# A change to a kernel

A Trainium2 kernel in raw Bass. Each change is traced through the code before it is run; then its result is given, and at the end why.

## The inputs

The reference program's inputs, by name, type and shape:

~~~text
x: float32 [3125, 64]
src: int32 [53125]
dst: int32 [53125]
edge_attr_16: float32 [53125, 16]
L0_gnn_W1: float32 [64, 64]
L0_gnn_b1: float32 [64]
L0_gnn_W2: float32 [64, 64]
L0_gnn_b2: float32 [64]
L0_gnn_gamma: float32 [64]
L0_gnn_beta: float32 [64]
L1_gnn_W1: float32 [64, 256]
L1_gnn_b1: float32 [256]
L1_gnn_W2: float32 [256, 256]
L1_gnn_b2: float32 [256]
L1_gnn_W3: float32 [256, 64]
L1_gnn_b3: float32 [64]
L2_gnn_enc_W: float32 [64, 64]
L2_gnn_enc_b: float32 [64]
L2_gnn_msg_W1: float32 [3, 144, 64]
L2_gnn_msg_b1: float32 [3, 64]
L2_gnn_msg_W2: float32 [3, 64, 64]
L2_gnn_msg_b2: float32 [3, 64]
L2_gnn_gru_Wih: float32 [3, 64, 192]
L2_gnn_gru_Whh: float32 [3, 64, 192]
L2_gnn_gru_bih: float32 [3, 192]
L2_gnn_gru_bhh: float32 [3, 192]
L2_gnn_ro_W1: float32 [64, 64]
L2_gnn_ro_b1: float32 [64]
L2_gnn_ro_W2: float32 [64, 64]
L2_gnn_ro_b2: float32 [64]
L3_gnn_W1: float32 [64, 64]
L3_gnn_a_src1: float32 [64]
L3_gnn_a_dst1: float32 [64]
L3_gnn_b1: float32 [64]
L3_gnn_W2: float32 [64, 64]
L3_gnn_a_src2: float32 [64]
L3_gnn_a_dst2: float32 [64]
L3_gnn_b2: float32 [64]
~~~

## The kernel

This version passes the check below. Parts that the changes do not touch are left out, as marked.

~~~python
from contextlib import ExitStack
import concourse.bass as bass
from concourse import mybir
F32 = mybir.dt.float32
I32 = mybir.dt.int32
ALU = mybir.AluOpType
ACT = mybir.ActivationFunctionType
AX = mybir.AxisListType
P = 128
N, E, D = 3125, 53125, 64
NT = -(-N // P)
NP = NT * P
L = -(-E // P)
COLS, SLOTS = 8, 2
L = -(-L // (COLS * SLOTS)) * COLS * SLOTS
EP = P * L
NG = L // COLS
TRIPS = NG // SLOTS
COUNT_FROM = 6
COUNT_TO = COUNT_FROM + -(-NT // 2)
NTP = -(-NT // 2) * 2
W = D + 1
WG = D + 2
HID = 256
EF = 16
CH = 512
NC = -(-NP // CH)
BN_EPS = LN_EPS = 1e-5
SLOPE = 0.2
BIG = 1e30
NLAYER = 3
ZERO_W = L * D // TRIPS
ZERO_STORES = TRIPS + 3
PARTS = 4
LP = L // PARTS
UNROLL = 5
SKIP = 1 << 20
NORM = [("std", "A"), ("norm", "V")]
PHASES = {
# ... lines 40 to 53 left out
UNFILLED = ("std", "norm", "tanh", "state", "gself", "gexp")
def is_filled(name):
    return not any(u in name for u in UNFILLED)
def wave(phase):
    names = [name for name, _ in PHASES[phase]]
    return [(names[k], step - k) for step in range(NC + len(names) - 1) for k in reversed(range(len(names)))
            if 0 <= step - k < NC]
ORDER = [item for phase in PHASES for item in wave(phase)]
WHO = {name: who for stages in PHASES.values() for name, who in stages}
# ... lines 63 to 66 left out
        FILLED_AT[_name, _c] = _count["P"]
    _count[WHO[_name]] += 1
    DONE_AT[_name, _c] = _count[WHO[_name]]
def tiles(c):
    return range(c * CH // P, min(NT, (c + 1) * CH // P))
def cols(c):
    return slice(c * CH, min(NP, (c + 1) * CH))
class Chain:
    def __init__(self, eng, sem):
        self.eng, self.sem, self.n, self.base = eng, sem, 0, None
    def value(self):
        return self.n if self.base is None else self.base + self.n
    def link(self, ins):
        ins.then_inc(self.sem, 1)
        self.n += 1
        self.eng.wait_ge(self.sem, self.value())
    def loop(self, i, per_trip):
        self.start, self.per_trip = self.n, per_trip
        self.base, self.n = i * per_trip, self.start
    def end(self, trips):
        assert self.n == self.start + self.per_trip, self.n - self.start
        self.base, self.n = None, self.start + trips * self.per_trip
def build(nc, a, out):
    with ExitStack() as ctx:
        ctx.enter_context(nc.allow_non_contiguous_dma(reason="a few columns of one value per partition"))
        def sb(name, shape, dt=F32):
            return ctx.enter_context(nc.sbuf_tensor(name, shape, dt))
        def sem(name):
            return ctx.enter_context(nc.semaphore(name))
        def dram(name, shape, dt=F32):
            return nc.dram_tensor(name, shape, dt, kind="Internal").ap()
# ... lines 98 to 100 left out
        q_at_start = dram("q_at_start", (EP, D))
# ... lines 102 to 105 left out
        big = sb("big", [P, L * WG])
        FM = [big[:, k * NP:(k + 1) * NP] for k in range(8)]
# ... lines 108 to 111 left out
        same = sb("same", [P, L])
# ... lines 113 to 119 left out
        xN = sb("xN", [P, NT, D])
        yN = sb("yN", [P, NT, W])
        gN = sb("gN", [P, NT, WG])
        ringG = sb("ringG", [P, SLOTS, COLS * WG])
        ringQ = sb("ringQ", [P, SLOTS, COLS * D])
        ringE = sb("ringE", [EF, SLOTS, COLS * P])
        idx_s = sb("idx_s", [P, SLOTS, COLS], I32)
# ... lines 127 to 133 left out
        node_f = sb("node_f", [P, NTP])
# ... lines 135 to 137 left out
        first = sb("first", [P, NT])
# ... lines 139 to 169 left out
        w_e = sb("w_e", [EF, NLAYER, D])
# ... lines 171 to 176 left out
        ro1, ro2, c_ro = sb("ro1", [P, D]), sb("ro2", [D, D]), sb("c_ro", [D, 2])
        gw = sb("gw", [D, 2, D])
        g_src, g_dst, g_b = sb("g_src", [P, 2, D]), sb("g_dst", [P, 2, D]), sb("g_b", [P, 2, D])
        ps = ctx.enter_context(nc.psum_tensor("ps", [P, 8, 512], F32))
        src_in, edges_in, x_in, weights_in = sem("src_in"), sem("edges_in"), sem("x_in"), sem("weights_in")
        consts_made = sem("consts_made")
        zero_made, zeros_out = sem("zero_made"), sem("zeros_out")
# ... lines 184 to 189 left out
        pens_ready, pens_turned = sem("pens_ready"), sem("pens_turned")
        filled, done_a, done_v = sem("filled"), sem("done_a"), sem("done_v")
        vchain = sem("vchain")
        staged = sem("staged")
        turn, turn_a = sem("turn"), sem("turn_a")
        gathered = [sem(f"gathered{s}") for s in range(SLOTS)]
        slot_open = [sem(f"slot_open{s}") for s in range(SLOTS)]
        q_in = [sem(f"q_in{s}") for s in range(SLOTS)]
        ef_in = [sem(f"ef_in{s}") for s in range(SLOTS)]
        edge_product = sem("edge_product")
        edge_summed = sem("edge_summed")
        summed = sem("summed")
# ... lines 202 to 205 left out
        q_scattered, q_row_in, q_row_out = sem("q_scattered"), sem("q_row_in"), sem("q_row_out")
# ... lines 207 to 213 left out
        def done(name, c):
            return (done_a if WHO[name] == "A" else done_v), DONE_AT[name, c]
        src_d, dst_d, x_d, ef_d = a["src"], a["dst"], a["x"], a["edge_attr_16"]
        FILL = lambda name, c: (filled, FILLED_AT[name, c])
        STATE = FM[1][D:P]
        pq = FM[6].rearrange("p (t d) -> p t d", t=NT)
        edge_rows = big[:, 3 * NP:3 * NP + NTP * L].bitcast(I32)
        def chunk_of(table, c):
            return table.rearrange("(t p) d -> p t d", p=P)[:, tiles(c).start:tiles(c).stop]
        def chunk(x, c, width=D):
            return x[:, tiles(c).start:tiles(c).stop, 0:width]
# ... lines 225 to 274 left out
            def store_sums(k, start, end):
                with sp.Fori(start, end) as i:
                    for s in range(SLOTS):
                        sp.wait_ge(summed, i * SLOTS + k * NG + s + 1)
                        sp.dma_start(sums_g[:, bass.ds((i * SLOTS + s) * COLS * D, COLS * D)],
                                     ringG[:, s, 0:COLS * D]).then_inc(slot_open[s], 16)
# ... lines 281 to 325 left out
        def _(pool):
            def made(ins, n):
                ins.then_inc(consts_made, 1)
                pool.wait_ge(consts_made, n)
# ... lines 330 to 336 left out
            def gather(out_ap, table, index):
                return pool.indirect_dma_start(out=out_ap, out_offset=None, in_=table,
                                               in_offset=bass.IndirectOffsetOnAxis(ap=index, axis=0))
            def scatter(table, index, in_ap):
                return pool.indirect_dma_start(out=table, out_offset=bass.IndirectOffsetOnAxis(ap=index, axis=0),
                                               in_=in_ap, in_offset=None, bounds_check=EP - 1, oob_is_err=False)
            def gather_pass(k, width, start=0, end=TRIPS):
                table = x_d if k == 0 else tab[k][:, :]
                if k:
                    pool.wait_ge(table_out, 16 * NC * k)
                with pool.Fori(start, end) as i:
                    for s in range(SLOTS):
                        pool.wait_ge(staged, i * SLOTS + k * NG + s + 1)
                        pool.sem_inc(turn, 1)
                        for u in range(COLS):
                            gather(ringG[:, s, u * width:(u + 1) * width], table,
                                   idx_s[:, s, u:u + 1]).then_inc(gathered[s], 16)
            def gather_sums(k):
                if k < 5:
                    for s in range(SLOTS):
                        pool.wait_ge(slot_open[s], 16 * ((k + 1) * TRIPS + 1))
                else:
                    pool.wait_ge(weighted_out, 16 * PARTS * (k - 4))
                source, width = (sums, D) if k < 5 else (sums_w, WG)
                for c in range(NC):
                    for t in tiles(c):
                        gather(gN[:, t, 0:width], source[:, :], end_i[:, t:t + 1]).then_inc(sums_in[c], 16)
# ... lines 364 to 399 left out
        def _(act):
            def stage_indices(k, i, s):
                act.wait_ge(slot_open[s], (i + (k * TRIPS + 1)) * 16)
                act.sem_inc(turn_a, 1)
                nc.scalar.copy(idx_s[:, s, :], src_i[:, bass.ds((i * SLOTS + s) * COLS, COLS)]).then_inc(staged, 1)
            def load_edges(l, i, s):
                act.wait_ge(edge_summed, i * SLOTS + l * NG + s + 1)
                act.dma_start(ringQ[:, s, :], q_g[:, bass.ds((i * SLOTS + s) * COLS * D, COLS * D)]
                              ).then_inc(q_in[s], 16)
                act.dma_start(ringE[:, s, :], ef_d[:, bass.ds((i * SLOTS + s) * COLS * P, COLS * P)]
                              ).then_inc(ef_in[s], 16)
            def drain(out_ap, in_ap, fn, bias=0.0):
                return nc.scalar.activation(out_ap, in_ap, fn, bias=bias)
            def run_wave(phase, work):
                for name, c in wave(phase):
                    if WHO[name] == "A":
                        if is_filled(name):
                            act.wait_ge(*FILL(name, c))
                        work[name](c, cols(c)).then_inc(done_a, 1)
            def bank(c, lo=0, hi=D):
                n = cols(c)
                return ps[lo:hi, c, 0:n.stop - n.start]
            def turn_to(array, rows=D):
                return lambda c, n: drain(array[0:rows, n], bank(c, 0, rows), ACT.Copy)
            def std(prev):
                def go(c, n):
                    act.wait_ge(*done(prev, c))
                    t = tiles(c)
                    return drain(rstd[:, t.start:t.stop], stat[:, t.start:t.stop], ACT.Sqrt)
                return go
            for s in range(SLOTS):
                act.sem_inc(slot_open[s], 16)
            act.sem_inc(edge_summed, SLOTS)
            act.wait_ge(src_in, 16)
            for s in range(SLOTS):
                stage_indices(0, 0, s)
            act.wait_ge(zero_made, 1)
            act.dma_start(ad_g, FM[0][:, 0:2 * L]).then_inc(zeros_out, 16)
            act.dma_start(sums[EP:EP + 1, :], FM[0][0:1, 0:D]).then_inc(zeros_out, 16)
            act.dma_start(sums_w[EP:EP + 1, :], FM[0][0:1, 0:WG]).then_inc(zeros_out, 16)
            act.dma_start(q_g[:, 0:ZERO_W], FM[0][:, 0:ZERO_W]).then_inc(zeros_out, 16)
            with act.Fori(1, TRIPS) as i:
# ... lines 442 to 446 left out
            run_wave("gin0", {
                "l0_T": turn_to(FM[0]),
                "l0_w1": lambda c, n: drain(FM[1][0:D, n], bank(c), ACT.Relu, c0[:, 0:1]),
                "l0_w2": lambda c, n: drain(FM[2][0:D, n], bank(c), ACT.Identity, c0[:, 1:2])})
            act.wait_ge(bn_scale_ready, 1)
            nc.scalar.activation(bn[:, 3:4], bn[:, 2:3], ACT.Sqrt).then_inc(bn_done, 1)
            act.wait_ge(bn_scale_ready, 2)
            nc.scalar.activation(FM[1][0:D, :], FM[2][0:D, :], ACT.Relu, bias=c0[:, 3:4],
                                 scale=bn[:, 5:6]).then_inc(bn_done, 1)
            run_wave("gin0_end", {"l0_std": std("l0_back")})
            with act.Fori(0, TRIPS) as i:
                for s in range(SLOTS):
                    stage_indices(1, i, s)
            run_wave("gin1", {
                "l1_T": turn_to(FM[0]),
                "l1_w1a": lambda c, n: drain(FM[1][:, n], bank(c, 0, P), ACT.Relu, c1[:, 0:1]),
# ... lines 463 to 467 left out
                "l2_T": turn_to(FM[0]),
                "enc": lambda c, n: drain(STATE[:, n], bank(c, D, P), ACT.Identity, enc_b[D:P])})
            for l in range(NLAYER):
                for s in range(SLOTS):
                    stage_indices(2 + l, 0, s)
                act.wait_ge(q_row_out, 16 * (l + 1))
                for s in range(SLOTS):
                    load_edges(l, 0, s)
                with act.Fori(1, TRIPS) as i:
                    for s in range(SLOTS):
                        stage_indices(2 + l, i, s)
                        load_edges(l, i, s)
                def gates(c, n, l=l):
                    drain(FM[4][D:P, n], bank(c), ACT.Sigmoid, b_z[0:D, l, 0:1])
                    return drain(FM[3][D:P, n], bank(c, D, P), ACT.Sigmoid, b_r[D:P, l, 0:1])
                def new_value(c, n, l=l):
                    act.wait_ge(*done(f"cell{l}", c))
                    return drain(FM[5][D:P, n], FM[5][D:P, n], ACT.Tanh, b_n[D:P, l, 0:1])
                run_wave(f"gru{l}", {
# ... lines 487 to 489 left out
                    "ro2": lambda c, n: drain(FM[3][0:D, n], bank(c), ACT.Identity, c_ro[:, 1:2]),
                    "l2_std": std("l2_back"), "gT0": turn_to(FM[0])})
            for l in range(2):
                with act.Fori(0, TRIPS) as i:
                    for s in range(SLOTS):
                        stage_indices(5 + l, i, s)
                act.wait_ge(gap_ready, l + 1)
                nc.scalar.activation(wgt[:], wgt[:], ACT.Exp).then_inc(weights_ready, 1)
                def self_weight(c, n, l=l):
                    act.wait_ge(*done(f"gself{l}", c))
                    t = tiles(c)
                    return drain(self_w[:, t.start:t.stop], self_w[:, t.start:t.stop], ACT.Exp)
                run_wave(f"gat{l}", {f"gexp{l}": self_weight, "gT1": turn_to(FM[0]), "l3_std": std("gcarry1")})
        @block.vector
        def _(v):
            chain = Chain(v, vchain)
            link = chain.link
            def wide(value, width=D):
                return value.unsqueeze(2).to_broadcast([P, value.shape[1], width])
            def leaky(out_ap, in_ap):
                return v.scalar_tensor_tensor(out_ap, in_ap, SLOPE, in_ap, ALU.mult, ALU.max)
            def banked(c, width=D):
                return ps[:, c, :].rearrange("p (t d) -> p t d", d=P)[:, 0:len(tiles(c)), 0:width]
            def run_wave(phase, work):
                for name, c in wave(phase):
                    if WHO[name] == "V":
                        work[name](c).then_inc(done_v, 1)
                        v.wait_ge(*done(name, c))
            v.memset(FM[0], 0.0).then_inc(zero_made, 1)
            link(v.memset(carry[:], 0.0))
            link(v.memset(carry_q[:], 0.0))
            v.wait_ge(edges_in, 5 * 16)
            link(v.tensor_copy(dst_f[:], dst_i[:]))
            link(v.memset(same[:, 0:1], 0.0))
            link(v.tensor_tensor(same[:, 1:L], dst_f[:, 1:L], dst_f[:, 0:L - 1], ALU.is_equal))
            v.wait_ge(consts_made, 6)
            link(v.tensor_copy(FM[2], FM[1].bitcast(I32)))
            v.tensor_scalar(spans[:], FM[2], dst_f[:, 0:1], None, ALU.is_gt).then_inc(rows_before, 1)
            link(v.tensor_copy(node_f[:], node_i[:]))
            link(v.tensor_copy(tail[:], tail_i[:]))
# ... lines 530 to 535 left out
            v.wait_ge(counts_ready, 1)
            link(v.tensor_scalar(edge_row[:, 0:NT], ps[:, 7, 0:NT], -1.0, 0.0, ALU.add, ALU.max))
            v.tensor_copy(edge_row_i[:], edge_row[:]).then_inc(edge_rows_ready, 1)
            def sum_columns(s, i, rows):
                for u in range(COLS):
                    now = rows[:, u * D:(u + 1) * D]
                    prev = carry[:] if u == 0 else rows[:, (u - 1) * D:u * D]
                    link(v.scalar_tensor_tensor(now, prev, same[:, bass.ds((i * SLOTS + s) * COLS + u, 1)], now,
                                                ALU.mult, ALU.add))
            def sum_group(k, s, i):
                rows = ringG[:, s, 0:COLS * D]
                sum_columns(s, i, rows)
                v.tensor_copy(carry[:], rows[:, (COLS - 1) * D:]).then_inc(summed, 1)
                v.wait_ge(summed, i * SLOTS + k * NG + s + 1)
            def sum_pass(k, start=0, end=TRIPS, counting=False):
                with v.Fori(start, end) as i:
                    chain.loop(i - start, SLOTS * (COLS + 2 * counting))
                    for s in range(SLOTS):
                        v.wait_ge(gathered[s], (i + (k * TRIPS + 1)) * 16 * COLS)
                        sum_group(k, s, i)
                        if counting:
                            t = (i - start) * SLOTS + s
                            link(v.tensor_scalar(logit[:], edge_rows[:, bass.ds(t * L, L)], 1.0, None, ALU.mult))
                            link(v.tensor_scalar(wgt[:], logit[:], node_f[:, bass.ds(t, 1)], 0.0, ALU.is_lt, ALU.add,
                                                 accum_out=count[:, bass.ds(t, 1)]))
                    chain.end(end - start)
            def message_pass(k, l):
                with v.Fori(0, TRIPS) as i:
                    chain.loop(i, SLOTS * (2 * COLS + 3))
                    for s in range(SLOTS):
                        v.wait_ge(q_in[s], (i + (l * TRIPS + 1)) * 16)
                        q, rows = ringQ[:, s, :], ringG[:, s, 0:COLS * D]
                        for u in range(COLS):
                            now = q[:, u * D:(u + 1) * D]
                            prev = carry_q[:] if u == 0 else q[:, (u - 1) * D:u * D]
                            link(v.scalar_tensor_tensor(now, prev, same[:, bass.ds((i * SLOTS + s) * COLS + u, 1)],
                                                        now, ALU.mult, ALU.add))
                        link(v.tensor_copy(carry_q[:], q[:, (COLS - 1) * D:]))
                        v.wait_ge(edge_product, i * SLOTS + l * NG + s + 1)
                        link(v.tensor_tensor(q, ps[:, 6 + s, :], q, ALU.add))
                        v.wait_ge(gathered[s], (i + (k * TRIPS + 1)) * 16 * COLS)
                        v.tensor_tensor(rows, rows, q, ALU.add).then_inc(edge_summed, 1)
                        v.wait_ge(edge_summed, i * SLOTS + l * NG + SLOTS + s + 1)
                        link(v.tensor_scalar(rows, rows, 0.0, None, ALU.max))
                        sum_group(k, s, i)
                    chain.end(TRIPS)
            def variance(c):
                y, t = chunk(yN, c), tiles(c)
                sq = chunk(FM[7][:, 0:NT * D].rearrange("p (t d) -> p t d", d=D), c)
                st = stat[:, t.start:t.stop]
                link(v.tensor_reduce(st, y, AX.X, ALU.add))
                link(v.tensor_scalar(st, st, 1.0 / D, None, ALU.mult))
                link(v.tensor_tensor(y, y, wide(st), ALU.subtract))
                link(v.tensor_tensor(sq, y, y, ALU.mult))
                link(v.tensor_reduce(st, sq, AX.X, ALU.add))
                return v.tensor_scalar(st, st, 1.0 / D, LN_EPS, ALU.mult, ALU.add)
            def norm(prefix, dst):
                def go(c):
                    t = tiles(c)
                    v.wait_ge(*done(prefix + "_std", c))
                    r = rstd[:, t.start:t.stop]
                    link(v.reciprocal(r, r))
                    return v.tensor_tensor(chunk(dst, c), chunk(yN, c), wide(r), ALU.mult)
                return go
            def back(name):
                def go(c):
                    v.wait_ge(*FILL(name, c))
                    link(v.tensor_tensor(chunk(yN, c), chunk(xN, c), banked(c), ALU.add))
                    return variance(c)
                return go
            def node_sums(name, k, extra):
                def go(c):
                    v.wait_ge(sums_in[c], 16 * len(tiles(c)) * (k + 1))
                    v.wait_ge(*FILL(name, c))
                    link(v.tensor_tensor(chunk(yN, c), chunk(gN, c), banked(c), ALU.add))
                    return extra(c)
                return go
            def add_x(c):
                return v.tensor_tensor(chunk(yN, c), chunk(yN, c), chunk(xN, c), ALU.add)
            def message_table(l):
                def go(c):
                    v.wait_ge(*FILL(f"pq{l}", c))
                    return v.tensor_tensor(chunk(pq, c, P), banked(c, P), b_pq[:, l, :].unsqueeze(1).to_broadcast(
                        [P, len(tiles(c)), P]), ALU.add)
                return go
# ... lines 621 to 665 left out
            link(v.reciprocal(bn[:, 4:5], bn[:, 3:4]))
            v.tensor_tensor(bn[:, 5:6], bn[:, 4:5], c0[:, 2:3], ALU.mult).then_inc(bn_scale_ready, 1)
            run_wave("gin0_end", {"l0_back": back("l0_back"), "l0_norm": norm("l0", xN)})
            sum_pass(1)
            v.wait_ge(table_out, 16 * NC)
            run_wave("gin1", {"l1_carry": node_sums("l1_carry", 1, add_x), "l1_back": back("l1_back"),
                              "l1_norm": norm("l1", xN), "pq0": message_table(0)})
# ... lines 673 to 685 left out
                    return v.tensor_copy(g[:, :, 0], logits[:, :, 1])
                return go
            for l in range(NLAYER):
                message_pass(2 + l, l)
                def count_edges(c):
                    t = tiles(c)
                    return v.tensor_copy(yN[:, t.start:t.stop, D], deg[:, t.start:t.stop])
                def cell(c, l=l):
                    v.wait_ge(*FILL(f"cell{l}", c))
                    v.wait_ge(*done(f"rz{l}", c))
                    n = cols(c)
                    w, x = n.stop - n.start, FM[5][D:P, n]
                    link(v.scalar_tensor_tensor(x, ps[D:P, c, 0:w], b_n[D:P, l, 1:2], FM[3][D:P, n], ALU.add,
                                                ALU.mult))
                    return v.tensor_tensor(x, x, ps[0:D, c, 0:w], ALU.add)
                def state(c, l=l):
                    v.wait_ge(*done(f"tanh{l}", c))
                    n = cols(c)
                    h, x = STATE[:, n], FM[5][D:P, n]
                    link(v.tensor_tensor(h, h, x, ALU.subtract))
                    link(v.tensor_tensor(h, h, FM[4][D:P, n], ALU.mult))
                    return v.tensor_tensor(h, h, x, ALU.add)
# ... lines 708 to 711 left out
            for l in range(2):
                k = 5 + l
                with v.Fori(0, TRIPS) as i:
                    for s in range(SLOTS):
                        v.wait_ge(gathered[s], (i + (k * TRIPS + 1)) * 16 * COLS)
                        v.tensor_scalar(big[:, bass.ds((i * SLOTS + s) * COLS * WG, COLS * WG)], ringG[:, s, :], 1.0,
                                        None, ALU.mult).then_inc(slot_open[s], 16)
                for s in range(SLOTS):
                    v.wait_ge(slot_open[s], 16 * ((k + 1) * TRIPS + 1))
                link(v.tensor_copy(logit[:], every[:, :, 0]))
                v.wait_ge(ad_in, 16 * (l + 1))
# ... lines 723 to 764 left out
                def self_gap(c, k=k):
                    v.wait_ge(sums_in[c], 16 * len(tiles(c)) * (k + 1))
                    t = slice(tiles(c).start, tiles(c).stop)
                    link(v.tensor_scalar(tmp[:, t], has[:, t], BIG, -BIG, ALU.mult, ALU.add))
                    link(v.tensor_tensor(tmp[:, t], tmp[:, t], gN[:, t, 0], ALU.add))
                    link(v.tensor_tensor(tmp[:, t], tmp[:, t], self_s[:, t], ALU.max))
                    return v.tensor_tensor(self_w[:, t], self_s[:, t], tmp[:, t], ALU.subtract)
# ... lines 772 to 792 left out
        def _(pe):
# ... lines 794 to 802 left out
            def run_wave(phase, work):
                names = [name for name, _ in PHASES[phase]]
                for name, c in wave(phase):
                    if is_filled(name):
                        k = names.index(name)
                        if k:
                            pe.wait_ge(*done(names[k - 1], c))
                        work[name](c).then_inc(filled, 1)
            def carries(tails, width=D):
                def go(c):
                    for j, t in enumerate(tiles(c)):
                        mm = pe.matmul(ps[:, c, j * P:j * P + width], spans[:, t * P:(t + 1) * P], tails,
                                       start=True, stop=True)
                    return mm
                return go
            def turn(source, width=D):
                def go(c):
                    for j, t in enumerate(tiles(c)):
                        mm = pe.transpose(ps[0:width, c, j * P:(j + 1) * P], source[:, t, 0:width], ident[:])
                    return mm
                return go
            def turn_back(source):
                def go(c):
                    for j, t in enumerate(tiles(c)):
                        mm = pe.transpose(ps[:, c, j * P:j * P + D], source[0:D, t * P:(t + 1) * P], ident[0:D, 0:D])
                    return mm
                return go
            def product(pairs, rows=D):
                def go(c):
                    n = cols(c)
                    for q, (wt, x) in enumerate(pairs):
                        mm = pe.matmul(ps[0:rows, c, 0:n.stop - n.start], wt, x[:, n], start=(q == 0),
                                       stop=(q == len(pairs) - 1))
                    return mm
                return go
            def node_product(x, wt, width):
                def go(c):
                    for j, t in enumerate(tiles(c)):
                        mm = pe.matmul(ps[:, c, j * P:j * P + width], x[:, t * P:(t + 1) * P], wt, start=True,
                                       stop=True)
                    return mm
                return go
            pe.wait_ge(summed, NG)
            run_wave("gin0", {"l0_carry": carries(carry[:]), "l0_T": turn(yN),
                              "l0_w1": product([(w01[:], FM[0][0:D])]), "l0_w2": product([(w02[:], FM[1][0:D])])})
            pe.wait_ge(bn_done, 2)
            run_wave("gin0_end", {"l0_back": turn_back(FM[1])})
            pe.wait_ge(summed, 2 * NG)
            run_wave("gin1", {
                "l1_carry": carries(carry[:]), "l1_T": turn(yN),
                "l1_w1a": product([(w11[:, 0:P], FM[0][0:D])], P), "l1_w1b": product([(w11[:, P:HID], FM[0][0:D])], P),
# ... lines 854 to 857 left out
                "pq0": node_product(STATE, w_pq[D:P, 0, :], 2 * D)})
            for l in range(NLAYER):
                pe.wait_ge(*done(f"pq{l}", NC - 1))
                with pe.Fori(0, TRIPS) as i:
                    for s in range(SLOTS):
                        pe.wait_ge(ef_in[s], (i + (l * TRIPS + 1)) * 16)
                        for u in range(COLS):
                            mm = pe.matmul(ps[:, 6 + s, u * D:(u + 1) * D], ringE[:, s, u * P:(u + 1) * P],
                                           w_e[:, l, :], start=True, stop=True)
                        mm.then_inc(edge_product, 1)
                pe.wait_ge(summed, (3 + l) * NG)
                work = {f"carry{l}": carries(carry[:]), f"T{l}": turn(yN, W),
                        f"agg{l}": product([(w_m2[:, l, :], FM[0][0:W])]),
# ... lines 871 to 887 left out
_LAID_OUT = ("x", "src", "dst", "edge_attr_16")
def kernel(**inputs):
# ... lines 890 to 893 left out
    arrays = {k: np.ascontiguousarray(v) for k, v in inputs.items() if k not in _LAID_OUT}
    x, src, dst, ef = (np.asarray(inputs[k]) for k in _LAID_OUT)
    arrays["x"] = np.concatenate([x, np.zeros((NP - N, D), x.dtype)])
    arrays["src"] = np.concatenate([src, np.zeros(EP - E, src.dtype)]).reshape(P, L)
    arrays["dst"] = np.concatenate([dst, np.full(EP - E, N, dst.dtype)]).reshape(P, L)
    arrays["none"] = np.full((1, 1), -1, dst.dtype)
    padded = np.concatenate([ef, np.zeros((EP - E, EF), ef.dtype)]).reshape(P, L, EF)
    arrays["edge_attr_16"] = np.ascontiguousarray(padded.transpose(2, 1, 0)).reshape(EF, L * P)
    aps = {k: nc.dram_tensor(f"in_{k}", v.shape, mybir.dt.from_np(v.dtype), kind="ExternalInput").ap()
           for k, v in arrays.items()}
    out = nc.dram_tensor("out_nodes", (N, D), F32, kind="ExternalOutput").ap()
# ... lines 905 to 908 left out
~~~

## The check

Each version is built for the chip and then run in the instruction-level simulator with its race detector on. The run must end, and the outputs must be finite and agree with the reference within bounds. A version can fail by a data race, a semaphore race, a deadlock, NaN or inf, wrong values, a read of memory that it has not written, or a refusal by the build. The simulator fills memory that was never written with NaN and refuses most reads of bytes that still belong to an earlier tile. The race detector takes semaphore waits and drains, with what follows from them, as order. Queue order serves between TensorE's matmuls and transposes, except in the row-tile case below; on another engine it does not order a compute instruction's write after an earlier compute instruction's read, whatever the distance. It also counts as data races, when nothing orders them, two engines on one PSUM bank and 32-partition quadrant, reads included; two matmuls from different row tiles of one tiling mode into one bank and quadrant; and two Pool instructions in which different Q7 cores both read or both write the same 16 partitions, the cores being counted from each operand's start partition. A wait on an engine's compute instruction covers its earlier compute instructions. Most reads of SBUF or PSUM bytes last written under another tensor's name are refused, padding included.

## Change 1, to the kernel above

~~~diff
--- before.py
+++ after.py
@@ -3,6 +3,8 @@
 from concourse import mybir
 F32 = mybir.dt.float32
 I32 = mybir.dt.int32
+I16 = mybir.dt.int16
+BF16 = mybir.dt.bfloat16
 ALU = mybir.AluOpType
 ACT = mybir.ActivationFunctionType
 AX = mybir.AxisListType
@@ -29,6 +31,8 @@
 SLOPE = 0.2
 BIG = 1e30
 NLAYER = 3
+PIECES = 4
+HOT = 4
 ZERO_W = L * D // TRIPS
 ZERO_STORES = TRIPS + 3
 PARTS = 4
@@ -67,6 +71,48 @@
         FILLED_AT[_name, _c] = _count["P"]
     _count[WHO[_name]] += 1
     DONE_AT[_name, _c] = _count[WHO[_name]]
+class Pass:
+    def __init__(self, k, span, step=0):
+        self.k, self.span = k, span
+        self.groups = span // COLS
+        self.bodies = L // span
+        self.hot = list(range(step - 1, span, step)) if step else []
+        self.step, self.u = step, len(self.hot)
+    def hot_in(self, j):
+        return [(b - j * COLS, n) for n, b in enumerate(self.hot) if b // COLS == j]
+    def gathers(self, j, use):
+        return COLS - (len(self.hot_in(j)) if use else 0)
+    def turn(self, i, j):
+        return i * (self.groups // SLOTS) + j // SLOTS
+    def pieces(self, j):
+        per = PIECES // self.groups
+        return range(j * per, (j + 1) * per)
+    def gathered(self, i, j, use):
+        s = j % SLOTS
+        mine = [g for g in range(self.groups) if g % SLOTS == s]
+        first = sum(self.gathers(g, False) for g in mine)
+        each = sum(self.gathers(g, bool(self.hot)) for g in mine)
+        here = sum(self.gathers(g, use) for g in mine if g <= j)
+        before = sum(p.total(s) for p in PASSES[:self.k])
+        return before + here + ((i - 1) * each + first if use else i * first)
+    def total(self, s):
+        mine = [g for g in range(self.groups) if g % SLOTS == s]
+        return sum(self.gathers(g, False) + (self.bodies - 1) * self.gathers(g, bool(self.hot)) for g in mine)
+    def unit(self, i):
+        return i - 1 + sum(p.bodies - 1 for p in PASSES[:self.k] if p.hot)
+    def run(self, eng, body):
+        if not self.hot:
+            with eng.Fori(0, self.bodies) as i:
+                body(i, False, False)
+            return
+        body(0, False, True)
+        with eng.Fori(1, self.bodies - 1) as i:
+            body(i, True, True)
+        body(self.bodies - 1, True, False)
+PASSES = [Pass(0, SLOTS * COLS), Pass(1, SLOTS * COLS, 5), Pass(2, 2 * SLOTS * COLS, COLS),
+          Pass(3, 2 * SLOTS * COLS, COLS), Pass(4, 2 * SLOTS * COLS, COLS), Pass(5, SLOTS * COLS),
+          Pass(6, SLOTS * COLS)]
+PIECE_TILES = [range(NT * j // PIECES, NT * (j + 1) // PIECES) for j in range(PIECES)]
 def tiles(c):
     return range(c * CH // P, min(NT, (c + 1) * CH // P))
 def cols(c):
@@ -177,6 +223,13 @@
         ro1, ro2, c_ro = sb("ro1", [P, D]), sb("ro2", [D, D]), sb("c_ro", [D, 2])
         gw = sb("gw", [D, 2, D])
         g_src, g_dst, g_b = sb("g_src", [P, 2, D]), sb("g_dst", [P, 2, D]), sb("g_b", [P, 2, D])
+        split = FM[0].bitcast(BF16).rearrange("p (t j) -> p t j", t=NT)[:, :, 0:3 * D]
+        hot = big[:, 2 * NP:4 * NP].bitcast(BF16).rearrange("p (t e) -> p t e", t=NT)
+        parts = FM[4][:, 0:HOT * 3 * D]
+        part_sum = FM[4][:, HOT * 3 * D:HOT * 4 * D]
+        rest = FM[5][:, 0:NT * D].rearrange("p (t d) -> p t d", d=D)
+        src_all = FM[7][:, 0:HOT * P].bitcast(I32)
+        src_hot = FM[7][:, HOT * P:HOT * P * 3 // 2].bitcast(I16)
         ps = ctx.enter_context(nc.psum_tensor("ps", [P, 8, 512], F32))
         src_in, edges_in, x_in, weights_in = sem("src_in"), sem("edges_in"), sem("x_in"), sem("weights_in")
         consts_made = sem("consts_made")
@@ -190,8 +243,12 @@
         pens_ready, pens_turned = sem("pens_ready"), sem("pens_turned")
         filled, done_a, done_v = sem("filled"), sem("done_a"), sem("done_v")
         vchain = sem("vchain")
+        split_ready = sem("split_ready")
+        src_all_in, src_hot_ready = sem("src_all_in"), sem("src_hot_ready")
+        hot_ready, hot_used = sem("hot_ready"), sem("hot_used")
+        parts_ready, parts_used = sem("parts_ready"), sem("parts_used")
         staged = sem("staged")
-        turn, turn_a = sem("turn"), sem("turn_a")
+        turn, turn_a, turn_v = sem("turn"), sem("turn_a"), sem("turn_v")
         gathered = [sem(f"gathered{s}") for s in range(SLOTS)]
         slot_open = [sem(f"slot_open{s}") for s in range(SLOTS)]
         q_in = [sem(f"q_in{s}") for s in range(SLOTS)]
@@ -344,13 +401,21 @@
                 table = x_d if k == 0 else tab[k][:, :]
                 if k:
                     pool.wait_ge(table_out, 16 * NC * k)
-                with pool.Fori(start, end) as i:
-                    for s in range(SLOTS):
-                        pool.wait_ge(staged, i * SLOTS + k * NG + s + 1)
+                way = PASSES[k]
+                def body(i, use, make):
+                    for j in range(way.groups):
+                        s = j % SLOTS
+                        pool.wait_ge(staged, i * way.groups + k * NG + j + 1)
                         pool.sem_inc(turn, 1)
                         for u in range(COLS):
-                            gather(ringG[:, s, u * width:(u + 1) * width], table,
-                                   idx_s[:, s, u:u + 1]).then_inc(gathered[s], 16)
+                            if not (use and j * COLS + u in way.hot):
+                                gather(ringG[:, s, u * width:(u + 1) * width], table,
+                                       idx_s[:, s, u:u + 1]).then_inc(gathered[s], 16)
+                if k:
+                    way.run(pool, body)
+                else:
+                    with pool.Fori(start, end) as i:
+                        body(i, False, False)
             def gather_sums(k):
                 if k < 5:
                     for s in range(SLOTS):
@@ -408,6 +473,38 @@
                               ).then_inc(q_in[s], 16)
                 act.dma_start(ringE[:, s, :], ef_d[:, bass.ds((i * SLOTS + s) * COLS * P, COLS * P)]
                               ).then_inc(ef_in[s], 16)
+            def load_sources(way, i):
+                act.wait_ge(src_hot_ready, way.unit(i) + 1)
+                act.dma_start(src_all[:, 0:way.u * P].rearrange("p (b e) -> p b e", e=P),
+                              a["src_columns"][bass.ds(i * way.span + way.step - 1, way.u, way.step), :]
+                              .partition_broadcast(P)).then_inc(src_all_in, 16)
+            def unit_work(way, i, use, make):
+                if make:
+                    n = way.unit(i + 1)
+                    act.wait_ge(src_all_in, (n + 1) * 16)
+                    act.wait_ge(hot_ready, (n + 1) * PIECES)
+                    act.sem_inc(turn_a, 1)
+                    nc.scalar.copy(src_hot[:, 0:way.u * P], src_all[:, 0:way.u * P]).then_inc(src_hot_ready, 1)
+                if use:
+                    n = way.unit(i)
+                    act.wait_ge(hot_used, (n + 2) * PIECES)
+                    act.wait_ge(parts_used, n + 1)
+                    nc.scalar.copy(parts[:, 0:way.u * 3 * D].rearrange("p (u j) -> p u j", j=3 * D),
+                                   ps[:, 0:way.u, 0:3 * D]).then_inc(parts_ready, 1)
+            def act_pass(k, edges=None):
+                way = PASSES[k]
+                def body(i, use, make):
+                    if make:
+                        load_sources(way, i + 1)
+                    for j in range(way.groups):
+                        s = j % SLOTS
+                        group = i * way.groups + j
+                        stage_indices(k, i * (way.groups // SLOTS) + j // SLOTS, s)
+                        if edges is not None:
+                            load_edges(edges, i * (way.groups // SLOTS) + j // SLOTS, s)
+                        if j == 0:
+                            unit_work(way, i, use, make)
+                way.run(act, body)
             def drain(out_ap, in_ap, fn, bias=0.0):
                 return nc.scalar.activation(out_ap, in_ap, fn, bias=bias)
             def run_wave(phase, work):
@@ -430,6 +527,8 @@
             for s in range(SLOTS):
                 act.sem_inc(slot_open[s], 16)
             act.sem_inc(edge_summed, SLOTS)
+            act.sem_inc(src_hot_ready, 1)
+            act.sem_inc(parts_ready, 1)
             act.wait_ge(src_in, 16)
             for s in range(SLOTS):
                 stage_indices(0, 0, s)
@@ -454,9 +553,7 @@
             nc.scalar.activation(FM[1][0:D, :], FM[2][0:D, :], ACT.Relu, bias=c0[:, 3:4],
                                  scale=bn[:, 5:6]).then_inc(bn_done, 1)
             run_wave("gin0_end", {"l0_std": std("l0_back")})
-            with act.Fori(0, TRIPS) as i:
-                for s in range(SLOTS):
-                    stage_indices(1, i, s)
+            act_pass(1)
             run_wave("gin1", {
                 "l1_T": turn_to(FM[0]),
                 "l1_w1a": lambda c, n: drain(FM[1][:, n], bank(c, 0, P), ACT.Relu, c1[:, 0:1]),
@@ -468,15 +565,7 @@
                 "l2_T": turn_to(FM[0]),
                 "enc": lambda c, n: drain(STATE[:, n], bank(c, D, P), ACT.Identity, enc_b[D:P])})
             for l in range(NLAYER):
-                for s in range(SLOTS):
-                    stage_indices(2 + l, 0, s)
-                act.wait_ge(q_row_out, 16 * (l + 1))
-                for s in range(SLOTS):
-                    load_edges(l, 0, s)
-                with act.Fori(1, TRIPS) as i:
-                    for s in range(SLOTS):
-                        stage_indices(2 + l, i, s)
-                        load_edges(l, i, s)
+                act_pass(2 + l, l)
                 def gates(c, n, l=l):
                     drain(FM[4][D:P, n], bank(c), ACT.Sigmoid, b_z[0:D, l, 0:1])
                     return drain(FM[3][D:P, n], bank(c, D, P), ACT.Sigmoid, b_r[D:P, l, 0:1])
@@ -490,9 +579,7 @@
                     "ro2": lambda c, n: drain(FM[3][0:D, n], bank(c), ACT.Identity, c_ro[:, 1:2]),
                     "l2_std": std("l2_back"), "gT0": turn_to(FM[0])})
             for l in range(2):
-                with act.Fori(0, TRIPS) as i:
-                    for s in range(SLOTS):
-                        stage_indices(5 + l, i, s)
+                act_pass(5 + l)
                 act.wait_ge(gap_ready, l + 1)
                 nc.scalar.activation(wgt[:], wgt[:], ACT.Exp).then_inc(weights_ready, 1)
                 def self_weight(c, n, l=l):
@@ -518,6 +605,8 @@
             v.memset(FM[0], 0.0).then_inc(zero_made, 1)
             link(v.memset(carry[:], 0.0))
             link(v.memset(carry_q[:], 0.0))
+            v.sem_inc(hot_ready, PIECES)
+            v.sem_inc(parts_used, 1)
             v.wait_ge(edges_in, 5 * 16)
             link(v.tensor_copy(dst_f[:], dst_i[:]))
             link(v.memset(same[:, 0:1], 0.0))
@@ -536,49 +625,103 @@
             v.wait_ge(counts_ready, 1)
             link(v.tensor_scalar(edge_row[:, 0:NT], ps[:, 7, 0:NT], -1.0, 0.0, ALU.add, ALU.max))
             v.tensor_copy(edge_row_i[:], edge_row[:]).then_inc(edge_rows_ready, 1)
-            def sum_columns(s, i, rows):
+            def sum_columns(group, rows):
                 for u in range(COLS):
                     now = rows[:, u * D:(u + 1) * D]
                     prev = carry[:] if u == 0 else rows[:, (u - 1) * D:u * D]
-                    link(v.scalar_tensor_tensor(now, prev, same[:, bass.ds((i * SLOTS + s) * COLS + u, 1)], now,
+                    link(v.scalar_tensor_tensor(now, prev, same[:, bass.ds(group * COLS + u, 1)], now,
                                                 ALU.mult, ALU.add))
-            def sum_group(k, s, i):
+            def split_table(k, table):
+                link(v.tensor_copy(split[:, :, 0:D], table))
+                link(v.tensor_tensor(rest, table, split[:, :, 0:D], ALU.subtract))
+                link(v.tensor_copy(split[:, :, D:2 * D], rest))
+                v.tensor_tensor(split[:, :, 2 * D:], rest, split[:, :, D:2 * D], ALU.subtract).then_inc(split_ready, 1)
+            def make_pieces(way, i, j):
+                n = way.unit(i)
+                for q in way.pieces(j):
+                    v.wait_ge(src_hot_ready, n + 2)
+                    v.wait_ge(hot_used, n * PIECES + q + 1)
+                    v.sem_inc(turn_v, 1)
+                    for t in PIECE_TILES[q]:
+                        ins = v.tensor_scalar(hot[:, t, 0:way.u * P], src_hot[:, 0:way.u * P], node_f[:, t:t + 1],
+                                              None, ALU.is_equal)
+                    ins.then_inc(hot_ready, 1)
+            def take_products(way, i, j, s):
+                part = parts[:, 0:way.u * 3 * D].rearrange("p (u k d) -> p u k d", k=3, d=D)
+                both = part_sum[:, 0:way.u * D].rearrange("p (u d) -> p u d", d=D)
+                if way.hot_in(j) and way.hot_in(j)[0][1] == 0:
+                    v.wait_ge(parts_ready, way.unit(i) + 2)
+                    v.sem_inc(turn_v, 1)
+                    link(v.tensor_tensor(both, part[:, :, 2], part[:, :, 1], ALU.add))
+                for u, n in way.hot_in(j):
+                    link(v.tensor_tensor(ringG[:, s, u * D:(u + 1) * D], both[:, n], part[:, n, 0], ALU.add))
+                if way.hot_in(j) and way.hot_in(j)[-1][1] == way.u - 1:
+                    v.sem_inc(parts_used, 1)
+            def sum_group(k, s, group):
                 rows = ringG[:, s, 0:COLS * D]
-                sum_columns(s, i, rows)
+                sum_columns(group, rows)
                 v.tensor_copy(carry[:], rows[:, (COLS - 1) * D:]).then_inc(summed, 1)
-                v.wait_ge(summed, i * SLOTS + k * NG + s + 1)
+                v.wait_ge(summed, group + (k * NG + 1))
             def sum_pass(k, start=0, end=TRIPS, counting=False):
                 with v.Fori(start, end) as i:
                     chain.loop(i - start, SLOTS * (COLS + 2 * counting))
                     for s in range(SLOTS):
                         v.wait_ge(gathered[s], (i + (k * TRIPS + 1)) * 16 * COLS)
-                        sum_group(k, s, i)
+                        sum_group(k, s, i * SLOTS + s)
                         if counting:
                             t = (i - start) * SLOTS + s
                             link(v.tensor_scalar(logit[:], edge_rows[:, bass.ds(t * L, L)], 1.0, None, ALU.mult))
                             link(v.tensor_scalar(wgt[:], logit[:], node_f[:, bass.ds(t, 1)], 0.0, ALU.is_lt, ALU.add,
                                                  accum_out=count[:, bass.ds(t, 1)]))
                     chain.end(end - start)
+            def pooled_pass(k):
+                way = PASSES[k]
+                def body(i, use, make):
+                    links = way.groups * COLS + (1 + way.u if use else 0)
+                    if not isinstance(i, int):
+                        chain.loop(i - 1, links)
+                    for j in range(way.groups):
+                        s = j % SLOTS
+                        v.wait_ge(gathered[s], way.gathered(i, j, use) * 16)
+                        if use:
+                            take_products(way, i, j, s)
+                        sum_group(k, s, i * way.groups + j)
+                        if make:
+                            make_pieces(way, i + 1, j)
+                    if not isinstance(i, int):
+                        chain.end(way.bodies - 2)
+                way.run(v, body)
             def message_pass(k, l):
-                with v.Fori(0, TRIPS) as i:
-                    chain.loop(i, SLOTS * (2 * COLS + 3))
-                    for s in range(SLOTS):
-                        v.wait_ge(q_in[s], (i + (l * TRIPS + 1)) * 16)
+                way = PASSES[k]
+                def body(i, use, make):
+                    links = way.groups * (2 * COLS + 3) + (1 + way.u if use else 0)
+                    if not isinstance(i, int):
+                        chain.loop(i - 1, links)
+                    for j in range(way.groups):
+                        s, turn = j % SLOTS, way.turn(i, j)
+                        group = i * way.groups + j
+                        v.wait_ge(q_in[s], (turn + (l * TRIPS + 1)) * 16)
                         q, rows = ringQ[:, s, :], ringG[:, s, 0:COLS * D]
                         for u in range(COLS):
                             now = q[:, u * D:(u + 1) * D]
                             prev = carry_q[:] if u == 0 else q[:, (u - 1) * D:u * D]
-                            link(v.scalar_tensor_tensor(now, prev, same[:, bass.ds((i * SLOTS + s) * COLS + u, 1)],
-                                                        now, ALU.mult, ALU.add))
+                            link(v.scalar_tensor_tensor(now, prev, same[:, bass.ds(group * COLS + u, 1)], now,
+                                                        ALU.mult, ALU.add))
                         link(v.tensor_copy(carry_q[:], q[:, (COLS - 1) * D:]))
-                        v.wait_ge(edge_product, i * SLOTS + l * NG + s + 1)
+                        v.wait_ge(edge_product, group + (l * NG + 1))
                         link(v.tensor_tensor(q, ps[:, 6 + s, :], q, ALU.add))
-                        v.wait_ge(gathered[s], (i + (k * TRIPS + 1)) * 16 * COLS)
+                        v.wait_ge(gathered[s], way.gathered(i, j, use) * 16)
+                        if use:
+                            take_products(way, i, j, s)
                         v.tensor_tensor(rows, rows, q, ALU.add).then_inc(edge_summed, 1)
-                        v.wait_ge(edge_summed, i * SLOTS + l * NG + SLOTS + s + 1)
+                        v.wait_ge(edge_summed, group + (l * NG + SLOTS + 1))
                         link(v.tensor_scalar(rows, rows, 0.0, None, ALU.max))
-                        sum_group(k, s, i)
-                    chain.end(TRIPS)
+                        sum_group(k, s, group)
+                        if make:
+                            make_pieces(way, i + 1, j)
+                    if not isinstance(i, int):
+                        chain.end(way.bodies - 2)
+                way.run(v, body)
             def variance(c):
                 y, t = chunk(yN, c), tiles(c)
                 sq = chunk(FM[7][:, 0:NT * D].rearrange("p (t d) -> p t d", d=D), c)
@@ -666,7 +809,8 @@
             link(v.reciprocal(bn[:, 4:5], bn[:, 3:4]))
             v.tensor_tensor(bn[:, 5:6], bn[:, 4:5], c0[:, 2:3], ALU.mult).then_inc(bn_scale_ready, 1)
             run_wave("gin0_end", {"l0_back": back("l0_back"), "l0_norm": norm("l0", xN)})
-            sum_pass(1)
+            split_table(1, xN[:])
+            pooled_pass(1)
             v.wait_ge(table_out, 16 * NC)
             run_wave("gin1", {"l1_carry": node_sums("l1_carry", 1, add_x), "l1_back": back("l1_back"),
                               "l1_norm": norm("l1", xN), "pq0": message_table(0)})
@@ -686,6 +830,7 @@
                     return v.tensor_copy(g[:, :, 0], logits[:, :, 1])
                 return go
             for l in range(NLAYER):
+                split_table(2 + l, pq[:, :, 0:D])
                 message_pass(2 + l, l)
                 def count_edges(c):
                     t = tiles(c)
@@ -713,7 +858,7 @@
                 k = 5 + l
                 with v.Fori(0, TRIPS) as i:
                     for s in range(SLOTS):
-                        v.wait_ge(gathered[s], (i + (k * TRIPS + 1)) * 16 * COLS)
+                        v.wait_ge(gathered[s], PASSES[k].gathered(i, s, False) * 16)
                         v.tensor_scalar(big[:, bass.ds((i * SLOTS + s) * COLS * WG, COLS * WG)], ringG[:, s, :], 1.0,
                                         None, ALU.mult).then_inc(slot_open[s], 16)
                 for s in range(SLOTS):
@@ -842,11 +987,40 @@
                                        stop=True)
                     return mm
                 return go
+            def multiply_piece(way, i, q):
+                n = way.unit(i)
+                if q == 0:
+                    pe.wait_ge(parts_ready, n + 1)
+                pe.wait_ge(hot_ready, (n + 1) * PIECES + q + 1)
+                for t in PIECE_TILES[q]:
+                    for u in range(way.u):
+                        mm = pe.matmul(ps[:, u, 0:3 * D], hot[:, t, u * P:(u + 1) * P],
+                                       split[:, t], start=(t == 0), stop=(t == NT - 1))
+                mm.then_inc(hot_used, 1)
+            def pe_pass(k, l=None):
+                way = PASSES[k]
+                pe.wait_ge(split_ready, k)
+                def body(i, use, make):
+                    for j in range(way.groups):
+                        s = j % SLOTS
+                        if l is not None:
+                            pe.wait_ge(ef_in[s], (way.turn(i, j) + (l * TRIPS + 1)) * 16)
+                            for u in range(COLS):
+                                mm = pe.matmul(ps[:, 6 + s, u * D:(u + 1) * D], ringE[:, s, u * P:(u + 1) * P],
+                                               w_e[:, l, :], start=True, stop=True)
+                            mm.then_inc(edge_product, 1)
+                        if make:
+                            for q in way.pieces(j):
+                                multiply_piece(way, i + 1, q)
+                way.run(pe, body)
+                pe.wait_ge(parts_ready, way.unit(way.bodies - 1) + 2)
+            pe.sem_inc(hot_used, PIECES)
             pe.wait_ge(summed, NG)
             run_wave("gin0", {"l0_carry": carries(carry[:]), "l0_T": turn(yN),
                               "l0_w1": product([(w01[:], FM[0][0:D])]), "l0_w2": product([(w02[:], FM[1][0:D])])})
             pe.wait_ge(bn_done, 2)
             run_wave("gin0_end", {"l0_back": turn_back(FM[1])})
+            pe_pass(1)
             pe.wait_ge(summed, 2 * NG)
             run_wave("gin1", {
                 "l1_carry": carries(carry[:]), "l1_T": turn(yN),
@@ -858,13 +1032,7 @@
                 "pq0": node_product(STATE, w_pq[D:P, 0, :], 2 * D)})
             for l in range(NLAYER):
                 pe.wait_ge(*done(f"pq{l}", NC - 1))
-                with pe.Fori(0, TRIPS) as i:
-                    for s in range(SLOTS):
-                        pe.wait_ge(ef_in[s], (i + (l * TRIPS + 1)) * 16)
-                        for u in range(COLS):
-                            mm = pe.matmul(ps[:, 6 + s, u * D:(u + 1) * D], ringE[:, s, u * P:(u + 1) * P],
-                                           w_e[:, l, :], start=True, stop=True)
-                        mm.then_inc(edge_product, 1)
+                pe_pass(2 + l, l)
                 pe.wait_ge(summed, (3 + l) * NG)
                 work = {f"carry{l}": carries(carry[:]), f"T{l}": turn(yN, W),
                         f"agg{l}": product([(w_m2[:, l, :], FM[0][0:W])]),
@@ -897,6 +1065,7 @@
     arrays["src"] = np.concatenate([src, np.zeros(EP - E, src.dtype)]).reshape(P, L)
     arrays["dst"] = np.concatenate([dst, np.full(EP - E, N, dst.dtype)]).reshape(P, L)
     arrays["none"] = np.full((1, 1), -1, dst.dtype)
+    arrays["src_columns"] = np.ascontiguousarray(arrays["src"].T)
     padded = np.concatenate([ef, np.zeros((EP - E, EF), ef.dtype)]).reshape(P, L, EF)
     arrays["edge_attr_16"] = np.ascontiguousarray(padded.transpose(2, 1, 0)).reshape(EF, L * P)
     aps = {k: nc.dram_tensor(f"in_{k}", v.shape, mybir.dt.from_np(v.dtype), kind="ExternalInput").ap()
~~~

### Trace

1. Hunks in the diff's order.
- Constants: I16, BF16, PIECES, HOT.
- `Pass`/`PASSES`: turn, gather and unit counts.
- Views of `big`: `split` in FM[0], `hot` in FM[2] and FM[3], `parts`/`part_sum` in FM[4], `rest` in FM[5], `src_all`/`src_hot` in FM[7].
- Semaphores: split_ready, src_all_in, src_hot_ready, hot_ready, hot_used, parts_ready, parts_used, turn_v.
- Pool: hot columns are no longer gathered.
- ACT: `load_sources`, `unit_work`, `act_pass`; the layer loop is replaced, and `act.wait_ge(q_row_out, 16 * (l + 1))` leaves with it.
- Vector: `split_table`, `make_pieces`, `take_products`, new pass bodies.
- PE: `multiply_piece` into banks 0 to u-1, and `pe_pass`.
- Host: `src_columns`.

2. Sizes. 416 columns per partition give NG = 52, TRIPS = 26, NT = 25, NP = 3200, NC = 7. Pass 1 has span 16, hot columns [4, 9, 14], u = 3, 2 groups and 26 bodies. Passes 2 to 4 have span 32, hot [7, 15, 23, 31], u = 4, 4 groups and 13 bodies. `hot` has 12800 bf16, or 512 per tile, which is 4 * 128. `split` takes 192 of 256 per tile. `parts` with `part_sum` takes 1024 of 3200. All fit.

3. Do the gather counts match? In pass 1, slot 0 issues 8 gathers in body 0 and 7 later. For i = 1 the wait is 208 + 7 + (0*7 + 8) = 223, against 208 + 8 + 7 issued. The last body, i = 25, gives 208 + 7 + 24*7 + 8 = 391, equal to 208 + 8 + 25*7. The counts agree.

4. Does the Vector chain close? Pass 1 links per body: 16 + 1 + 3 = 20. Message passes: 4*19 + 5 = 81, from 8 + 1 + 1 + 1 + 8 per group. The assertion compares these links with `per_trip`, so it holds, and `chain.end(way.bodies - 2)` fits `Fori(1, bodies - 1)`.

5. Can pass 1 deadlock? In body 0, ACT passes src_hot_ready >= 1 by its seed, then src_all_in >= 16 and hot_ready >= 4 by the seed, and copies, raising src_hot_ready to 2. Vector's `n + 2` = 2 is met, and hot_used >= q + 1 by PE's seed of 4. PE waits parts_ready >= 1 (seed) and hot_ready >= 5 to 8. In body 1 ACT waits hot_used >= 8 and parts_used >= 1, then raises parts_ready to 2, which Vector awaits. Both groups of body 0 are staged before ACT reaches that wait, so no cycle appears.

6. Counts on entering pass 2: unit(1) = 25; src_hot_ready is 26, hot_ready 104, hot_used 104, parts_ready 26. ACT needs hot_ready >= 104, and its copy gives 27, which Vector needs. In body 0 Vector makes piece 0 after group 0, PE multiplies it before edge product j = 1, and Vector's group 1 follows. At the last body only use remains: n = 36, parts_ready 38 after the copy, and PE's final wait is 38. The trips line up.

7. Are reused bytes guarded? `hot` piece q waits hot_used >= n*4 + q + 1, that is, the preceding unit's same piece. `src_hot` is rewritten after all four hot_ready increments. `parts` is rewritten after parts_used, which follows linked waits. PE's next `start=True` into banks 0 to 3 waits parts_ready for ACT's copy. The Trainium skill's PSUM page says `first_mm` clears a bank's bits per quadrant; the u accumulations sit in different banks, so they do not clear one another. Edge products stay in 6 and 7.

8. Is pass 1's first use of these bytes ordered? `src_all` overlaps Vector's `sq` in FM[7]; ACT's `l0_std` waits `done(l0_back, c)` up to c = 6, after the linked reads of `sq`. FM[0] is rewritten by Vector after the gin0_end waves, and PE waits `split_ready`. ringG columns filled by Vector follow the gathered wait, which follows staging and slot_open. These close.

9. Operands. `is_equal` yields bf16 0 or 1 from int16 and an fp32 column; both matmul operands are bf16, output fp32 in PSUM. Node t*128 + p meets `split[:, t]` on partition p. Three bf16 pieces keep the value to nearly fp32. Legal and of the right meaning, if `node_f` numbers nodes so (it is copied from `node_i`, whose fill is left out).

10. The removed block. The old layer order was: stage slots 0 and 1, `act.wait_ge(q_row_out, 16 * (l + 1))`, then `load_edges(l, 0, s)`. The new body calls `stage_indices`, then `load_edges` directly. Does another wait cover the q_row_out store? For l = 0, i = 0, j = 0 ACT executes:
- `load_sources(way, 1)`: src_hot_ready >= 26, raised by ACT itself;
- `stage_indices(2, 0, 0)`: slot_open[0] >= 53*16, met by the seed and passes 0 and 1;
- `load_edges(0, 0, 0)`: edge_summed >= 0 + 0 + 0 + 1, met at once by `act.sem_inc(edge_summed, SLOTS)`.
Then `act.dma_start(ringQ[:, s, :], q_g[...])` goes out.

11. When is q_g filled for layer 0? Its scatter and row code is left out, but the names are q_scattered, q_row_in, q_row_out, and the old wait asked 16 per layer immediately before the first read. The message table pq0 is produced by Vector in gin1, after pass 1. ACT's last printed step before the layer is "enc", earlier in the wave than pq0; nothing on ACT waits for pq0, its scatter or the row store. The first DMA's waits in step 10 rest on events preceding pq0.

12. Could a later party order it? Vector's message body waits q_in, which only says the load landed. Pool's table_out wait concerns gathers, and neither it nor hot_ready at count 104 (pass 1's pieces) concerns q. DMA queue position gives nothing: the skill's DMA page says two DMAs are ordered only by a completion semaphore. For slot 1 ACT's unit_work adds only src_all_in and hot_ready, so that load is equally bare. The DRAM read of q_g is therefore unordered with layer 0's q writes.

13. Layers 1 and 2 have the same gap: edge_summed >= l*52 + 1 is met by the previous layer's group 50 with the seed of 2. Stale q would be finite because of the zero stores, so wrong numbers would come second.

14. Weighing: the new one-hot machinery closes in counts and reuse. The lost q_row_out wait leaves an unordered DRAM write and read in every layer, on every schedule, and a race detector that follows semaphore order should report it before any output is compared. A data race is forecast.

Verdict before the run: it fails with a data race (chance of passing: 5 in 100).

### Result

The version failed with a data race.

~~~text
RaceCondition: Single-core race (core 0)
READ(q_at_start) without proper synchronization with prior op WRITE(q_at_start) that updates q_scattered to 16, but this READ only waited on q_scattered >= 0. Both are SDMA packets (numbered per (queue, engine) ring, over the whole run, in the order their producers registered them): prior is packet #833 on SWDGE queue 0 (qPoolDynamic) engine 0; current is packets on HWDGE queue of Activation (qActDynamicHW) engines 0,1,2,3,4,5,6,7,8,9,10,11,12,13,14,15 (#55 on engine 0): different DMA queues, and nothing but a waited semaphore orders packets across queues. Remedy: wait the earlier DMA's semaph [cut]
Prior Instruction I-993 :  PL DMACopy out=[dt.float32@q_at_start_set:[[64, 53248], [1, 64]]] in=[dt.float32@big_set+19264:[[27456, 128], [1, 64]], dt.int32@start_i_set:[[25, 128], [1, 1]], R[Pool_val_53247_991]] queue=qPoolDynamic mode=Copy oob_is_err=False cce_op=AluOpType.bypass single_packet=False ant_dge_precooked=False  update:S[q_scattered]+=16
Current Instruction I-3188 : ACT DMACopy wait:S[edge_summed]>=1 out=[dt.float32@ringQ_set:[[1024, 128], [1, 512]]] in=[dt.float32@q_at_start_set:[[26624, 128], [1, 512]]] queue=qActDynamicHW mode=Copy oob_is_err=True cce_op=AluOpType.bypass single_packet=False ant_dge_precooked=True  update:S[q_in0]+=16
Prior Instruction Traceback:
  File
~~~

## Trying a fix

Step 10 found this fault. Current I-3188 is the first `load_edges` read of `q_at_start`, with only `edge_summed` >= 1; prior I-993 is Pool's scatter raising `q_scattered` to 16. The read needs the deleted `q_row_out` wait in every layer; the remedy text is cut.

~~~diff
--- before.py
+++ after.py
@@ -505,4 +505,6 @@
                         if j == 0:
                             unit_work(way, i, use, make)
+                if edges is not None:
+                    act.wait_ge(q_row_out, 16 * (edges + 1))
                 way.run(act, body)
             def drain(out_ap, in_ap, fn, bias=0.0):
~~~

The wait again precedes every layer's first q load, with the old count of 16, 32, 48, and pass 1 skips it. It now also precedes the first staging. A deadlock would need the q scatter or row store to depend on that staging; the old order makes this unlikely, since a scatter after Pool's full gather loop would have deadlocked there too. The main risk is a fault in passes 2 to 4 that the race hid. Chance of passing: 83 in 100.

The patched version passed the check.

The pass confirms that the restored `q_row_out` wait closes the race and that the check finds no other fault behind it; the patched version was not run on a chip. It cures the fault with more order than needed: `load_sources` and the first staging of each layer now wait too, though neither touches q. Between `stage_indices` and `load_edges` in the first body would also do. The forecast's deadlock argument guesses at left-out Pool lines.

## Why change 1 failed

Only a waited semaphore orders packets on different DMA queues, as the run's message states; a wait that the waiting engine's own seed has already met orders nothing. Before the change, `act.wait_ge(q_row_out, 16 * (l + 1))` protected each layer's first loads, and every later load issued from ACT after it. That `q_row_out` follows the scatters rests on left-out lines and the passing run.

A chip could be harmed too: the DMA page gives only the completion semaphore as order, and a load could fetch stale q (not run).

The trace in hindsight. Step 10 decided it, noticing the wait that left with the removed block and the seeded wait that remained; steps 11 and 12 excluded other cover. Recounted: 223 and 391 gathers, 20 and 81 links, 26, 104 and 38 on the new semaphores, and group 50 (2 + 51 = 53) for layer 1 all hold.

Step 1 is too broad in saying that hot columns are no longer gathered: each pass's first body, with `use` false, still gathers all of them, as step 3 counts. Step 11 rested on left-out scatter lines and semaphore names; the message supplies the pair. Step 13's layers 1 and 2 were not run to a report, and its finite stale values lean on a partly left-out zero loop. The patched version's pass supports steps 3 to 9 in the simulator, including the counts and the reuse of `big`.

To carry over. When a loop is replaced by a shared pass function, list every wait in the removed block and find its counterpart before the first access it guarded; a wait already met by the waiting engine's own seed, as the first one on `edge_summed` was in layer 0, orders nothing, and a wait on other work, as in layers 1 and 2, does not cover the store.
